# A change to a kernel

A Trainium2 kernel in raw Bass. Each change is traced through the code before it is run; then its result is given, and at the end why.

## The inputs

The reference program's inputs, by name, type and shape:

~~~text
x: float32 [64, 128, 256]
adj: int32 [64, 128, 128]
L0_gnn_Wq: float32 [256, 256]
L0_gnn_bq: float32 [256]
L0_gnn_Wk: float32 [256, 256]
L0_gnn_bk: float32 [256]
L0_gnn_Wv: float32 [256, 256]
L0_gnn_bv: float32 [256]
L0_gnn_Wo: float32 [256, 256]
L0_gnn_bo: float32 [256]
L0_gnn_gamma: float32 [256]
L0_gnn_beta: float32 [256]
L1_gnn_Wq: float32 [256, 256]
L1_gnn_bq: float32 [256]
L1_gnn_Wk: float32 [256, 256]
L1_gnn_bk: float32 [256]
L1_gnn_Wv: float32 [256, 256]
L1_gnn_bv: float32 [256]
L1_gnn_gamma: float32 [256]
L1_gnn_beta: float32 [256]
~~~

## The kernel

This version passes the check below. Parts that the changes do not touch are left out, as marked.

~~~python
from contextlib import ExitStack
import numpy as np
import concourse.bass as bass
from concourse import mybir
FP32 = mybir.dt.float32
F32R = mybir.dt.float32r
I32 = mybir.dt.int32
ALU = mybir.AluOpType
ACT = mybir.ActivationFunctionType
B, N, D, H = 64, 128, 256, 8
HD = D // H
G = 4
C = D // 128
T = 2 * N
PAIRS = B // 2
NUM_HOP = 4
ALPHA = 0.1
LN_EPS = 1e-05
SCALE = 1.0 / float(np.sqrt(HD))
MASKED = -1.0e30
BIG = 3.0e38
class Pair:
    def __init__(self, number):
        self.number = number
    def __add__(self, d):
        return Pair(self.number + d)
    def __sub__(self, d):
        return Pair(self.number - d)
    @property
    def parity(self):
        return self.number % 2
    @property
    def real(self):
        return 0 <= self.number < PAIRS
    @property
    def last_two(self):
        return PAIRS - 2 <= self.number < PAIRS
    def is_(self, number):
        return self.number == number
class Count:
    def __init__(self, sem, per):
        self.sem, self.per = sem, per
    def at(self, pair, j=None):
        j = self.per if j is None else j
        return max(0, self.per * pair.number + j)
class DmaCount:
    def __init__(self, sems):
        self.sems = sems
    def sem(self, pair):
        return self.sems[pair.parity]
    def at(self, pair):
        return 16 * max(0, pair.number // 2 + 1)
def two_layers(nc, x, x_t, adj, w, rows, cols, ident_d, out):
    ctx = ExitStack()
    with ctx:
        def sb(name, shape, dt=FP32):
            return ctx.enter_context(nc.sbuf_tensor(name, shape, dt))
        def bank(name, n=1):
            return ctx.enter_context(nc.psum_tensor(name, [128, 512 * n], FP32))
        def count(name, per=1):
            return Count(ctx.enter_context(nc.semaphore(name)), per)
        def sem(name):
            return ctx.enter_context(nc.semaphore(name))
        def over_bc(name):
            return [[[count(f"{name}{l}_{b}{c}") for c in range(C)] for b in range(2)] for l in range(2)]
        def over_j(name):
            return [count(f"{name}{j}") for j in range(NUM_HOP)]
        P0, P1 = Pair(0), Pair(1)
        Q, R = Pair(PAIRS - 2), Pair(PAIRS - 1)
        NW = 7
        w_raw = [sb(f"w_raw{i}", [128, C, D]) for i in range(4, NW)]
        w_hi = sb("w_hi", [128, NW, C, D], F32R)
        w_lo = sb("w_lo", [128, NW, C, D], F32R)
        NR, NC = 6, 7
        BO0, GA0, BE0, BV1, GA1, BE1 = range(NR)
        BQ0c, BK0c, BQ1c, BK1c, BV0c, BE0c, GA0c = range(NC)
        row = sb("row", [128, NR, D])
        col = sb("col", [128, NC, C])
        bq0s = sb("bq0s", [128, C])
        spread_col = sb("spread_col", [128, 2, C, 128])
        bo_row = sb("bo_row", [128, 1, D])
        r_row = sb("r_row", [128, 1, D])
        b1_col = sb("b1_col", [128, 2, C])
        ident = sb("ident", [128, 128])
        mhalf = sb("mhalf", [128, 2])
        xt_in = [sb(f"xt_in{i}", [128, C, T]) for i in range(2)]
        x_in = [sb(f"x_in{i}", [128, 2, D]) for i in range(2)]
        adj_in = [sb(f"adj_in{i}", [128, 2, N], I32) for i in range(2)]
        mask = [sb(f"mask{i}", [128, 2, N]) for i in range(2)]
        def raw(i):
            if i < 4:
                return pT1[1][:, i // 2, 4 * (i % 2):4 * (i % 2) + 4, :].rearrange("p (c o) n -> p c (o n)", c=C)
            return w_raw[i - 4][:, :, :]
        xh = [sb(f"xh{l}", [128, C, T], F32R) for l in range(2)]
        xl = [sb(f"xl{l}", [128, C, T], F32R) for l in range(2)]
        qT = [sb(f"qT{l}", [128, C, T]) for l in range(2)]
        kT = [sb(f"kT{l}", [128, C, T]) for l in range(2)]
        sm = [sb(f"sm{l}", [128, 2, H, N]) for l in range(2)]
        nmax = [sb(f"nmax{l}", [128, 2, H]) for l in range(2)]
        ex = [sb(f"ex{l}", [128, 2, H, N]) for l in range(2)]
        tot = [sb(f"tot{l}", [128, 2, H]) for l in range(2)]
        rec = [sb(f"rec{l}", [128, 2, H]) for l in range(2)]
        pr = [sb(f"pr{l}", [128, 2, H, N]) for l in range(2)]
        v0 = sb("v0", [128, 2, D])
        v1 = [sb("v1", [128, 2, D]), w_raw[1]]
        v = [[v0, v0], v1]
        z0s = [sb("z0s", [128, 2, D]), w_raw[0]]
        pT0 = sb("pT0", [128, 2, H, N])
        pT1 = [sb(f"pT1_{i}", [128, 2, H, N]) for i in range(2)]
        pT = [[pT0, pT0], pT1]
        bst = [sb(f"bst{l}", [128, 2, 6]) for l in range(2)]
        mv = [sb(f"mv{l}", [128, 2, 2]) for l in range(2)]
        ve = [sb(f"ve{l}", [128, 2]) for l in range(2)]
        rstd = [sb(f"rstd{l}", [128, 2]) for l in range(2)]
        oh = sb("oh", [128, 2 * C, N], F32R)
        ol = sb("ol", [128, 2 * C, N], F32R)
        xb = sb("xb", [128, 2, D])
        y0 = sb("y0", [128, 2, D])
        xn = [sb(f"xn{i}", [128, 2, D]) for i in range(2)]
        zf = [sb(f"zf{i}", [128, 2, D]) for i in range(4)]
        hT = [sb(f"hT{i}", [128, 2 * C, N]) for i in range(2)]
        z = [sb(f"z{i}", [128, 2, D]) for i in range(2)]
        y1 = [sb(f"y1_{i}", [128, 2, D]) for i in range(2)]
        o_t = [sb(f"o_t{i}", [128, 2, D]) for i in range(2)]
        psS = bank("psS", 4)
        F = [bank(f"psF{i}") for i in range(4)]
        ps_q = [F[0], F[3]]
        ps_k = [F[2], F[1]]
        ps_v = [F[0], F[2]]
        ps_T = [[[F[3], F[3]], [F[2], F[1]]],
                [[F[0], F[3]], [F[1], F[3]]]]
        ps_av, ps_wo, ps_x1 = F[1], F[1], F[1]
        ps_h = [F[0], F[3], F[2], F[2]]
        ps_u = [F[2], F[0], F[0], F[3]]
        ps_fold_bo, ps_fold = F[1], F[3]
        qr = [count(f"q{l}_ready", 2) for l in range(2)]
        kr = [count(f"k{l}_ready", 2) for l in range(2)]
        vr = [count(f"v{l}_ready", 2) for l in range(2)]
        sr = [count(f"s{l}_ready") for l in range(2)]
        tr = over_bc("pT_ready")
        avr = count("av_ready")
        wor = count("wo_ready", 2)
        x1r = count("x1T_ready")
        hr = over_j("hopT_ready")
        zr = over_j("hop_ready")
# ... lines 146 to 158 left out
        x1l_s = count("x1l_saved")
        y_s = count("y0_saved")
        bn_s = [count(f"bn{l}_done") for l in range(2)]
        ag_s = [count(f"aggr{l}_done") for l in range(2)]
        ve_s = [count(f"var_eps{l}_done") for l in range(2)]
        xn_s = [count(f"xn{b}_done") for b in range(2)]
        on_s = [count(f"out{b}_normed") for b in range(2)]
        z_s = over_j("hop_saved")
        pT_s = over_bc("pT_saved")
        xb_s = count("xb_done")
        pr_s = [[count(f"probs{l}_{b}_done") for b in range(2)] for l in range(2)]
        rstd_s = [count(f"rstd{l}_done") for l in range(2)]
        z0_s = count("z0s_done")
        xg_s = count("xn_scaled")
        xr_s = count("residual_done")
        zf_s = count("zf_done")
        og_s = count("out_scaled")
        o_s = count("out_done")
        xt_s = DmaCount([sem("xt_even"), sem("xt_odd")])
        adj_s = DmaCount([sem("adj_even"), sem("adj_odd")])
        x_s = DmaCount([sem("x_even"), sem("x_odd")])
        st_s = DmaCount([sem("store_even"), sem("store_odd")])
        w_in = [sem(f"w_in{i}") for i in range(NW)]
        row_in = sem("rows_in")
        col_in = sem("columns_in")
        id_in = sem("ident_in")
        wh_s = sem("w_hi_done")
        wl_s = sem("w_lo_done")
        bq_s = sem("bq0s_done")
        sc_s = sem("spread_col_done")
        mh_s = sem("mhalf_done")
        fold_r = sem("folds_ready")
        rr_s = sem("r_row_begun")
        fold_s = sem("folds_saved")
        scaled_s = [sem(f"last_scaled{b}") for b in range(2)]
        end_s = [sem(f"last_out{b}") for b in range(2)]
        block = ctx.enter_context(nc.Block())
        W_ORDER = (0, 1, 2, 3, 4, 5, 6)
        def turn(i):
            return W_ORDER.index(i) + 1
        def run(step, begin, end):
            for t in range(begin, end):
                step(Pair(t))
        def both(r):
            return r.broadcast_to([128, 2, D])
        def along(r):
            return r.unsqueeze(2).broadcast_to([128, C, T])
        @block.sync
        def _(sp):
            def load_xt(p):
                if p.real:
                    sp.wait_ge(xl_s.sem, xl_s.at(p - 2))
                    sp.dma_start(xt_in[p.parity][:, :, :], x_t[bass.ds(p.number, 1)].rearrange("a p c t -> (a p) c t")
                                 ).then_inc(xt_s.sem(p), 16)
            def load_adj(p):
                if p.real:
                    sp.wait_ge(mask_s.sem, mask_s.at(p - 2))
                    sp.dma_start(adj_in[p.parity][:, :, :], adj[bass.ds(p.number * 2, 2)].rearrange("b n m -> n b m")
                                 ).then_inc(adj_s.sem(p), 16)
            def load_x(p):
                if p.real:
                    sp.wait_ge(xb_s.sem, xb_s.at(p - 2))
                    sp.dma_start(x_in[p.parity][:, :, :], x[bass.ds(p.number * 2, 2)].rearrange("b n d -> n b d")
                                 ).then_inc(x_s.sem(p), 16)
            def load_w(i):
                sp.dma_start(raw(i), w[i].rearrange("(c p) o -> p c o", p=128)).then_inc(w_in[i], 16)
            def store(p):
                if p.last_two:
                    for b in range(2):
                        sp.wait_ge(end_s[b], p.number - Q.number + 1)
                        sp.dma_start(out[p.number * 2 + b], o_t[p.parity][:, b, :]).then_inc(st_s.sem(p), 16)
                elif p.real:
                    sp.wait_ge(o_s.sem, o_s.at(p))
                    sp.dma_start(out[bass.ds(p.number * 2, 2)].rearrange("b n d -> n b d"), o_t[p.parity][:, :, :]
                                 ).then_inc(st_s.sem(p), 16)
            load_xt(P0)
            load_w(W_ORDER[0])
            load_w(W_ORDER[1])
            sp.dma_start(col[:, :, :], cols).then_inc(col_in, 16)
            load_adj(P0)
            load_w(W_ORDER[2])
            sp.dma_start(ident[:, :], ident_d).then_inc(id_in, 16)
            load_xt(P1)
            load_w(3)
            load_adj(P1)
            load_x(P0)
            sp.dma_start(row[:, :, :], rows.partition_broadcast(128)).then_inc(row_in, 16)
            load_w(4)
            load_w(5)
            load_w(6)
            def step(t):
                load_xt(t + 2)
                store(t - 9)
                load_x(t + 1)
                load_adj(t + 2)
            run(step, 0, PAIRS + 9)
            for p in (Q, R):
                sp.wait_ge(st_s.sem(p), st_s.at(p) + 16)
        @block.tensor
        def _(pe):
            def free(*after):
                for saved, p in after:
                    if p.real:
                        pe.wait_ge(saved.sem, saved.at(p))
                        return
            def weight(p, i):
                if p.is_(0):
                    pe.wait_ge(wh_s, turn(i))
                    pe.wait_ge(wl_s, turn(i))
            def project_T(l, i, c, dst, done):
                for kc in range(C):
                    for n, (held, moved) in enumerate(((w_hi, xh[l]), (w_hi, xl[l]), (w_lo, xh[l]))):
                        last = nc.tensor.matmul(dst[:, c * T:(c + 1) * T], held[:, i, kc, c * 128:(c + 1) * 128],
                                                moved[:, kc, :], start=(n == 0 and kc == 0),
                                                stop=(n == 2 and kc == C - 1))
                last.then_inc(done.sem, 1)
            def project(x_p, b, i, dst, done):
                for kc in range(C):
                    for n, (held, moved) in enumerate(((x_p[0], w_hi), (x_p[0], w_lo), (x_p[1], w_hi))):
                        last = nc.tensor.matmul(dst[:, b * D:(b + 1) * D], held(kc), moved[:, i, kc, :],
                                                start=(n == 0 and kc == 0), stop=(n == 2 and kc == C - 1))
                last.then_inc(done.sem, 1)
            def x_ready(l, p):
                if l:
                    pe.wait_ge(x1h_s.sem, x1h_s.at(p))
                    pe.wait_ge(x1l_s.sem, x1l_s.at(p))
                else:
                    pe.wait_ge(xh_s.sem, xh_s.at(p))
                    pe.wait_ge(xl_s.sem, xl_s.at(p))
            def queries(l, c, p):
                if p.real:
                    x_ready(l, p)
                    weight(p, 4 * l)
                    project_T(l, 4 * l, c, ps_q[l], qr[l])
            def keys(l, c, p):
                if p.real:
                    x_ready(l, p)
                    weight(p, 4 * l + 1)
                    project_T(l, 4 * l + 1, c, ps_k[l], kr[l])
            def values(l, b, p):
                if p.real:
                    x_ready(l, p)
                    weight(p, 4 * l + 2)
                    project([lambda kc, m=m: m[:, kc, b * N:(b + 1) * N] for m in (xh[l], xl[l])], b, 4 * l + 2,
                            ps_v[l], vr[l])
            def scores(l, p):
                if p.real:
                    pe.wait_ge(q_s[l].sem, q_s[l].at(p))
                    pe.wait_ge(k_s[l].sem, k_s[l].at(p))
                    for b in range(2):
                        for c in range(C):
                            for g in range(G):
                                r = slice(32 * g, 32 * g + 32)
                                o = 512 * g + (b * C + c) * N
                                last = nc.tensor.matmul(psS[:, o:o + N], qT[l][r, c, b * N:(b + 1) * N],
                                                        kT[l][r, c, b * N:(b + 1) * N], start=True, stop=True)
                    last.then_inc(sr[l].sem, 1)
            def turn_probs(l, b, c, p):
                if p.real:
                    if p.is_(0):
                        pe.wait_ge(id_in, 16)
                    pe.wait_ge(pr_s[l][b].sem, pr_s[l][b].at(p))
                    for g in range(G):
                        last = nc.tensor.transpose(ps_T[l][b][c][:, g * N:(g + 1) * N], pr[l][:, b, G * c + g, :],
                                                   ident[:, :])
                    last.then_inc(tr[l][b][c].sem, 1)
            def spread(p_T, dst, src, done):
                for b in range(2):
                    for c in range(C):
                        for g in range(G):
                            h = G * c + g
                            o = b * D + c * N
                            last = nc.tensor.matmul(dst[32 * g:32 * g + 32, o:o + N], src[:, b, h * HD:(h + 1) * HD],
                                                    p_T[:, b, h, :], start=True, stop=True)
                last.then_inc(done.sem, 1)
            def attend(p):
                if p.real:
                    pe.wait_ge(v_s[0].sem, v_s[0].at(p))
                    for saved in pT_s[0][0] + pT_s[0][1]:
                        pe.wait_ge(saved.sem, saved.at(p))
                    spread(pT0, ps_av, v0, avr)
            def output(b, p):
                if p.real:
                    weight(p, 3)
                    pe.wait_ge(oh_s.sem, oh_s.at(p))
                    pe.wait_ge(ol_s.sem, ol_s.at(p))
                    project([lambda c, m=m: m[:, b * C + c, :] for m in (oh, ol)], b, 3, ps_wo, wor)
            def turn_x1(p):
                if p.real:
                    for b in range(2):
                        pe.wait_ge(xn_s[b].sem, xn_s[b].at(p))
                    for kc in range(C):
                        for b in range(2):
                            o = kc * T + b * N
                            last = nc.tensor.transpose(ps_x1[:, o:o + N], xn[p.parity][:, b, kc * 128:(kc + 1) * 128],
                                                       ident[:, :])
                    last.then_inc(x1r.sem, 1)
            def hop(j, p):
                if p.real:
                    if j:
                        pe.wait_ge(z_s[j - 1].sem, z_s[j - 1].at(p))
                    else:
                        pe.wait_ge(v_s[1].sem, v_s[1].at(p))
                        for saved in pT_s[1][0] + pT_s[1][1]:
                            pe.wait_ge(saved.sem, saved.at(p))
                    spread(pT1[p.parity], ps_h[j], z[p.parity] if j else v1[p.parity], hr[j])
            def turn_hop(j, p):
                if p.real:
                    pe.wait_ge(hT_s[j].sem, hT_s[j].at(p))
                    for b in range(2):
                        for c in range(C):
                            o = b * D + c * 128
                            last = nc.tensor.transpose(ps_u[j][:, o:o + 128], hT[p.parity][:, b * C + c, :], ident[:, :])
                    last.then_inc(zr[j].sem, 1)
            def folds():
                pe.wait_ge(sc_s, 1)
                for n, i in ((0, 3), (1, 6)):
                    pe.wait_ge(w_in[i], 16)
                    for kc in range(C):
                        last = nc.tensor.matmul((ps_fold_bo, ps_fold)[n][:, :D], spread_col[:, n, kc, :],
                                                raw(i)[:, kc, :], start=(kc == 0), stop=(kc == C - 1))
                    last.then_inc(fold_r, 1)
                for n, i in ((0, 4), (1, 5)):
                    pe.wait_ge(w_in[i], 16)
                    for c in range(C):
                        o = D + n * C + c
                        for kc in range(C):
                            last = nc.tensor.matmul(ps_fold[:, o:o + 1], raw(i)[:, kc, c * 128:(c + 1) * 128],
                                                    col[:, BE0c, kc:kc + 1], start=(kc == 0), stop=(kc == C - 1))
                last.then_inc(fold_r, 1)
            def begin():
# ... lines 390 to 881 left out
        def _(act):
            def round_w(i):
                act.wait_ge(w_in[i], 16)
                if i < 4:
                    nc.scalar.activation(w_hi[:, i, :, :], raw(i), ACT.Copy).then_inc(wh_s, 1)
                else:
                    for kc in range(C):
                        last = nc.scalar.activation(w_hi[:, i, kc, :], raw(i)[:, kc, :], ACT.Copy,
                                                    scale=col[:, GA0c, kc:kc + 1])
                    last.then_inc(wh_s, 1)
            def save_v(l, p):
                if p.real:
                    act.wait_ge(vr[l].sem, vr[l].at(p))
                    if l:
                        act.wait_ge(hr[0].sem, hr[0].at(p - 2))
                        act.wait_ge(z0_s.sem, z0_s.at(p - 2))
                    else:
                        act.wait_ge(avr.sem, avr.at(p - 1))
                    nc.scalar.activation(v[l][p.parity][:, :, :], ps_v[l][:, :].rearrange("p (b d) -> p b d", b=2), ACT.Copy
                                         ).then_inc(v_s[l].sem, 1)
            def split_hi(p):
                if p.real:
                    act.wait_ge(xt_s.sem(p), xt_s.at(p))
                    act.wait_ge(vr[0].sem, vr[0].at(p - 1))
                    nc.scalar.activation(xh[0][:, :, :], xt_in[p.parity][:, :, :], ACT.Copy).then_inc(xh_s.sem, 1)
            def exp_two(l, b, c, two, p, masked=False, turned=False):
                if p.real:
                    if turned:
                        act.wait_ge(pr_s[l][b].sem, pr_s[l][b].at(p - 1))
                    if masked:
                        act.wait_ge(mx[l][b][c].sem, mx[l][b][c].at(p))
                    for h in (G * c + 2 * two, G * c + 2 * two + 1):
                        e = nc.scalar.activation(ex[l][:, b, h, :], sm[l][:, b, h, :], ACT.Exp, scale=-1.0,
                                                 bias=nmax[l][:, b, h:h + 1], accum_out=tot[l][:, b, h:h + 1])
                    e.then_inc(exps[l][b].sem, 1)
            def save_pT(l, b, c, p):
                if p.real:
                    act.wait_ge(tr[l][b][c].sem, tr[l][b][c].at(p))
                    if l:
                        act.wait_ge(hr[NUM_HOP - 1].sem, hr[NUM_HOP - 1].at(p - 2))
                    else:
                        act.wait_ge(avr.sem, avr.at(p - 1))
                    nc.scalar.activation(pT[l][p.parity][:, b, G * c:G * c + G, :],
                                         ps_T[l][b][c][:, :].rearrange("p (g n) -> p g n", g=G), ACT.Copy
                                         ).then_inc(pT_s[l][b][c].sem, 1)
            def save_oh(p):
                if p.real:
                    act.wait_ge(avr.sem, avr.at(p))
                    act.wait_ge(wor.sem, wor.at(p - 1))
                    nc.scalar.activation(oh[:, :, :], ps_av[:, :].rearrange("p (a n) -> p a n", n=N), ACT.Copy
                                         ).then_inc(oh_s.sem, 1)
            def save_x1h(p):
                if p.real:
                    act.wait_ge(x1r.sem, x1r.at(p))
                    act.wait_ge(vr[1].sem, vr[1].at(p - 1))
                    nc.scalar.activation(xh[1][:, :, :], ps_x1[:, :].rearrange("p (c t) -> p c t", c=C), ACT.Copy
                                         ).then_inc(x1h_s.sem, 1)
            def save_hop(j, p):
                if p.real:
                    act.wait_ge(hr[j].sem, hr[j].at(p))
                    if j == 0:
                        act.wait_ge(zr[NUM_HOP - 1].sem, zr[NUM_HOP - 1].at(p - 2))
                    nc.scalar.activation(hT[p.parity][:, :, :], ps_h[j][:, :].rearrange("p (a n) -> p a n", n=N),
                                         ACT.Copy, scale=1.0 - ALPHA).then_inc(hT_s[j].sem, 1)
            for i in W_ORDER[:3]:
                round_w(i)
            def begin():
# ... lines 949 to 1011 left out
                save_pT(1, 0, 1, Pair(0))
                act.wait_ge(wh_s, NW)
                act.wait_ge(wl_s, NW)
                act.wait_ge(fold_r, 3)
                save_v(1, Pair(1))
# ... lines 1017 to 1042 left out
                exp_two(1, 0, 1, 1, Pair(2), masked=True, turned=True)
                act.wait_ge(wh_s, NW)
                act.wait_ge(wl_s, NW)
                act.wait_ge(fold_r, 3)
                save_pT(1, 0, 1, Pair(1))
                act.wait_ge(wh_s, NW)
                act.wait_ge(wl_s, NW)
                act.wait_ge(fold_r, 3)
                save_pT(1, 0, 0, Pair(1))
                exp_two(0, 0, 0, 0, Pair(4), masked=True, turned=True)
                exp_two(1, 1, 0, 1, Pair(2), masked=True, turned=True)
                exp_two(0, 0, 1, 1, Pair(4), masked=True)
                act.wait_ge(wh_s, NW)
                act.wait_ge(wl_s, NW)
                act.wait_ge(fold_r, 3)
                save_pT(1, 1, 1, Pair(1))
                act.wait_ge(wh_s, NW)
                act.wait_ge(wl_s, NW)
                act.wait_ge(fold_r, 3)
                save_pT(1, 1, 0, Pair(1))
# ... lines 1063 to 1226 left out
        def _(dve):
            def split_w(i):
                dve.wait_ge(wh_s, turn(i))
                if i < 4:
                    nc.vector.tensor_tensor(w_lo[:, i, :, :], raw(i), w_hi[:, i, :, :].bitcast(FP32),
                                            ALU.subtract).then_inc(wl_s, 1)
                else:
                    for kc in range(C):
                        last = nc.vector.scalar_tensor_tensor(
                            out=w_lo[:, i, kc, :], in0=raw(i)[:, kc, :], scalar=col[:, GA0c, kc:kc + 1],
                            in1=w_hi[:, i, kc, :].bitcast(FP32), op0=ALU.mult, op1=ALU.subtract)
                    last.then_inc(wl_s, 1)
            def split_hi(p):
                if p.real:
                    dve.wait_ge(xt_s.sem(p), xt_s.at(p))
                    dve.wait_ge(vr[0].sem, vr[0].at(p - 1))
                    nc.vector.tensor_copy(xh[0][:, :, :], xt_in[p.parity][:, :, :]).then_inc(xh_s.sem, 1)
            def split_lo(p):
                if p.real:
                    dve.wait_ge(xh_s.sem, xh_s.at(p))
                    nc.vector.tensor_tensor(xl[0][:, :, :], xt_in[p.parity][:, :, :], xh[0][:, :, :].bitcast(FP32),
                                            ALU.subtract).then_inc(xl_s.sem, 1)
            def make_mask(p, last=(1, 0)):
                if p.real:
                    dve.wait_ge(adj_s.sem(p), adj_s.at(p))
                    read = mx[1][last[0]][last[1]]
                    dve.wait_ge(read.sem, read.at(p - 2))
                    nc.vector.tensor_scalar(mask[p.parity][:, :, :], adj_in[p.parity][:, :, :], 0.0, MASKED,
                                            ALU.is_equal, ALU.mult).then_inc(mask_s.sem, 1)
            def save_q(l, p):
                if p.real:
# ... lines 1258 to 1262 left out
                    if l:
                        last = nc.vector.tensor_tensor(qT[l][:, :, :], raw, along(b1_col[:, 0, :]), ALU.add)
                    else:
                        last = nc.vector.scalar_tensor_tensor(out=qT[l][:, :, :], in0=raw, scalar=SCALE,
                                                              in1=along(bq0s[:, :]), op0=ALU.mult, op1=ALU.add)
                    last.then_inc(q_s[l].sem, 1)
            def save_k(l, p):
                if p.real:
                    if l and p.is_(0):
                        dve.wait_ge(fold_s, 3)
                    dve.wait_ge(kr[l].sem, kr[l].at(p))
                    dve.wait_ge(sr[l].sem, sr[l].at(p - 1))
                    nc.vector.tensor_tensor(kT[l][:, :, :], ps_k[l][:, :].rearrange("p (c t) -> p c t", c=C),
                                            along(b1_col[:, 1, :] if l else col[:, BK0c, :]), ALU.add
                                            ).then_inc(k_s[l].sem, 1)
            def mask_scores(l, b, c, p):
                if p.real:
                    dve.wait_ge(sr[l].sem, sr[l].at(p))
                    dve.wait_ge(mask_s.sem, mask_s.at(p))
                    dve.wait_ge(exps[l][b].sem, exps[l][b].at(p - 1))
                    for g in range(G):
                        h, o = G * c + g, 512 * g + (b * C + c) * N
                        last = nc.vector.tensor_tensor_reduce(
                            sm[l][:, b, h, :], psS[:, o:o + N], mask[p.parity][:, b, :], -1.0, BIG,
                            ALU.add, ALU.min, nmax[l][:, b, h:h + 1])
                    last.then_inc(mx[l][b][c].sem, 1)
            def reciprocals(l, b, p):
                if p.real:
                    dve.wait_ge(exps[l][b].sem, exps[l][b].at(p))
                    dve.wait_ge(pr_s[l][b].sem, pr_s[l][b].at(p - 1))
                    nc.vector.reciprocal(rec[l][:, b, :], tot[l][:, b, :]).then_inc(rec_s[l][b].sem, 1)
            def save_hop(j, p):
                if p.real:
                    dve.wait_ge(hr[j].sem, hr[j].at(p))
                    if j == 0:
                        dve.wait_ge(zr[NUM_HOP - 1].sem, zr[NUM_HOP - 1].at(p - 2))
                    nc.vector.tensor_scalar(hT[p.parity][:, :, :], ps_h[j][:, :].rearrange("p (a n) -> p a n", n=N),
                                            1.0 - ALPHA, None, ALU.mult).then_inc(hT_s[j].sem, 1)
            def save_ol(p):
                if p.real:
                    dve.wait_ge(oh_s.sem, oh_s.at(p))
                    dve.wait_ge(wor.sem, wor.at(p - 1))
                    nc.vector.tensor_tensor(ol[:, :, :], ps_av[:, :].rearrange("p (a n) -> p a n", n=N),
                                            oh[:, :, :].bitcast(FP32), ALU.subtract).then_inc(ol_s.sem, 1)
            def save_x1l(p):
                if p.real:
                    dve.wait_ge(x1h_s.sem, x1h_s.at(p))
                    dve.wait_ge(vr[1].sem, vr[1].at(p - 1))
                    nc.vector.tensor_tensor(xl[1][:, :, :], ps_x1[:, :].rearrange("p (c t) -> p c t", c=C),
                                            xh[1][:, :, :].bitcast(FP32), ALU.subtract).then_inc(x1l_s.sem, 1)
            def save_y(p):
                if p.real:
                    dve.wait_ge(wor.sem, wor.at(p))
                    dve.wait_ge(xb_s.sem, xb_s.at(p))
                    for used in xn_s:
                        dve.wait_ge(used.sem, used.at(p - 1))
                    nc.vector.tensor_tensor(y0[:, :, :], ps_wo[:, :].rearrange("p (b d) -> p b d", b=2), xb[:, :, :],
                                            ALU.add).then_inc(y_s.sem, 1)
            def statistics(l, p):
                if p.real:
                    if l:
                        dve.wait_ge(z_s[NUM_HOP - 1].sem, z_s[NUM_HOP - 1].at(p))
                    else:
                        dve.wait_ge(y_s.sem, y_s.at(p))
                    y = y1[p.parity] if l else y0
                    for b in range(2):
                        last = nc.vector.bn_stats(bst[l][:, b, :], y[:, b, :])
                    last.then_inc(bn_s[l].sem, 1)
            def aggregate(l, p):
                if p.real:
                    dve.wait_ge(bn_s[l].sem, bn_s[l].at(p))
                    for b in range(2):
                        if l and (p - 1).last_two:
                            dve.wait_ge(end_s[b], 1)
                        else:
                            used = (on_s if l else xn_s)[b]
                            dve.wait_ge(used.sem, used.at(p - 1))
                    for b in range(2):
                        last = nc.vector.bn_aggr(mv[l][:, b, :], bst[l][:, b, :])
                    last.then_inc(ag_s[l].sem, 1)
            def add_eps(l, p):
                if p.real:
                    dve.wait_ge(ag_s[l].sem, ag_s[l].at(p))
                    dve.wait_ge(rstd_s[l].sem, rstd_s[l].at(p - 1))
                    nc.vector.tensor_scalar(ve[l][:, :], mv[l][:, :, 1], LN_EPS, None, ALU.add).then_inc(ve_s[l].sem, 1)
            def normalise(l, b, p):
                if p.real and not (l and p.last_two):
                    dve.wait_ge(rstd_s[l].sem, rstd_s[l].at(p))
                    if l:
                        dve.wait_ge(st_s.sem(p), st_s.at(p - 2))
                        y, dst, done = y1[p.parity], o_t[p.parity], on_s[b]
                    else:
                        dve.wait_ge(x1r.sem, x1r.at(p - 2))
                        dve.wait_ge(xg_s.sem, xg_s.at(p - 2))
                        y, dst, done = y0, xn[p.parity], xn_s[b]
                    nc.vector.tensor_scalar(dst[:, b, :], y[:, b, :], mv[l][:, b, 0:1], rstd[l][:, b:b + 1],
                                            ALU.subtract, ALU.mult).then_inc(done.sem, 1)
            def finish(b, p):
                if p.last_two:
                    n = p.number - Q.number + 1
                    dve.wait_ge(rstd_s[1].sem, rstd_s[1].at(p))
                    dve.wait_ge(st_s.sem(p), st_s.at(p - 2))
                    nc.vector.scalar_tensor_tensor(out=o_t[p.parity][:, b, :], in0=y1[p.parity][:, b, :],
                                                   scalar=mv[1][:, b, 0:1], in1=row[:, GA1, :],
                                                   op0=ALU.subtract, op1=ALU.mult).then_inc(scaled_s[b], 1)
                    dve.wait_ge(scaled_s[b], n)
                    nc.vector.scalar_tensor_tensor(out=o_t[p.parity][:, b, :], in0=o_t[p.parity][:, b, :],
                                                   scalar=rstd[1][:, b:b + 1], in1=row[:, BE1, :],
                                                   op0=ALU.mult, op1=ALU.add).then_inc(end_s[b], 1)
            def add_hop(j, p):
                if p.real:
                    dve.wait_ge(zr[j].sem, zr[j].at(p))
                    if j == NUM_HOP - 1:
                        dve.wait_ge(zf_s.sem, zf_s.at(p))
                        for used in on_s:
                            dve.wait_ge(used.sem, used.at(p - 2))
                        dst, add = y1[p.parity], zf[p.number % 4]
                    else:
                        if j == 0:
                            dve.wait_ge(z0_s.sem, z0_s.at(p))
                            dve.wait_ge(hr[NUM_HOP - 1].sem, hr[NUM_HOP - 1].at(p - 2))
                        dst, add = z[p.parity], z0s[p.parity]
                    nc.vector.tensor_tensor(dst[:, :, :], ps_u[j][:, :].rearrange("p (b d) -> p b d", b=2), add[:, :, :],
                                            ALU.add).then_inc(z_s[j].sem, 1)
            def save_fold(n):
                dve.wait_ge(fold_r, 3 if n else 1)
                if n == 0:
                    dve.wait_ge(row_in, 16)
                    nc.vector.tensor_tensor(bo_row[:, 0, :], ps_fold_bo[:, :D], row[:, BO0, :], ALU.add
                                            ).then_inc(fold_s, 1)
                elif n == 1:
                    nc.vector.tensor_tensor(r_row[:, 0, :], ps_fold[:, :D], row[:, BE0, :], ALU.add
                                            ).then_inc(rr_s, 1)
                    dve.wait_ge(rr_s, 1)
                    nc.vector.tensor_tensor(r_row[:, 0, :], r_row[:, 0, :], row[:, BV1, :], ALU.add).then_inc(fold_s, 1)
                else:
                    nc.vector.tensor_tensor(b1_col[:, :, :], ps_fold[:, D:D + 2 * C].rearrange("p (w c) -> p w c", w=2),
                                            col[:, BQ1c:BK1c + 1, :], ALU.add).then_inc(fold_s, 1)
            split_hi(P0)
            split_lo(P0)
            split_w(W_ORDER[0])
            dve.wait_ge(col_in, 16)
            nc.vector.tensor_scalar(bq0s[:, :], col[:, BQ0c, :], SCALE, None, ALU.mult).then_inc(bq_s, 1)
            split_w(W_ORDER[1])
            split_w(W_ORDER[2])
            nc.vector.tensor_copy(spread_col[:, :, :, :], col[:, BV0c:BE0c + 1, :].unsqueeze(3).broadcast_to([128, 2, C, 128])
                                  ).then_inc(sc_s, 1)
            def begin():
# ... lines 1411 to 1432 left out
                save_ol(Pair(0))
                for i in range(4, NW):
                    split_w(i)
                save_y(Pair(0))
# ... lines 1437 to 1713 left out
            end()
        @block.gpsimd
        def _(pool):
            nc.gpsimd.memset(mhalf[:, :], -0.5).then_inc(mh_s, 1)
            pool.wait_ge(mh_s, 1)
            def probabilities(l, b, p):
                if p.real:
                    pool.wait_ge(rec_s[l][b].sem, rec_s[l][b].at(p))
                    pool.wait_ge(tr[l][b][0].sem, tr[l][b][0].at(p - 1))
                    pool.wait_ge(tr[l][b][1].sem, tr[l][b][1].at(p - 1))
                    nc.gpsimd.tensor_tensor(pr[l][:, b, :, :], ex[l][:, b, :, :],
                                            rec[l][:, b, :].unsqueeze(2).broadcast_to([128, H, N]), ALU.mult
                                            ).then_inc(pr_s[l][b].sem, 1)
            def inverse_root(l, p):
                if p.real:
                    pool.wait_ge(ve_s[l].sem, ve_s[l].at(p))
                    for b in range(2):
                        if l and (p - 1).last_two:
                            pool.wait_ge(end_s[b], 1)
                        else:
                            used = (on_s if l else xn_s)[b]
                            pool.wait_ge(used.sem, used.at(p - 1))
                    nc.gpsimd.tensor_tensor(rstd[l][:, :], ve[l][:, :], mhalf[:, :], ALU.pow).then_inc(rstd_s[l].sem, 1)
            def add_bias(p):
                if p.real:
                    if p.is_(0):
                        pool.wait_ge(fold_s, 1)
                    pool.wait_ge(x_s.sem(p), x_s.at(p))
                    pool.wait_ge(y_s.sem, y_s.at(p - 1))
                    nc.gpsimd.tensor_tensor(xb[:, :, :], x_in[p.parity][:, :, :], both(bo_row[:, :, :]), ALU.add
                                            ).then_inc(xb_s.sem, 1)
            def scale_residual(p):
                if p.real:
                    if p.is_(0):
                        pool.wait_ge(row_in, 16)
                    for b in range(2):
                        pool.wait_ge(xn_s[b].sem, xn_s[b].at(p))
                    pool.wait_ge(z_s[NUM_HOP - 1].sem, z_s[NUM_HOP - 1].at(p - 4))
                    nc.gpsimd.tensor_tensor(zf[p.number % 4][:, :, :], xn[p.parity][:, :, :], both(row[:, GA0:GA0 + 1, :]),
                                            ALU.mult).then_inc(xg_s.sem, 1)
            def shift_residual(p):
                if p.real:
                    if p.is_(0):
                        pool.wait_ge(fold_s, 2)
                    pool.wait_ge(xg_s.sem, xg_s.at(p))
                    nc.gpsimd.tensor_tensor(zf[p.number % 4][:, :, :], zf[p.number % 4][:, :, :], both(r_row[:, :, :]), ALU.add
                                            ).then_inc(xr_s.sem, 1)
            def restart_term(p):
                if p.real:
                    pool.wait_ge(v_s[1].sem, v_s[1].at(p))
                    pool.wait_ge(z_s[NUM_HOP - 2].sem, z_s[NUM_HOP - 2].at(p - 2))
                    pool.wait_ge(zf_s.sem, zf_s.at(p - 2))
                    nc.gpsimd.tensor_scalar(z0s[p.parity][:, :, :], v1[p.parity][:, :, :], ALPHA, 0.0, ALU.mult, ALU.add
                                            ).then_inc(z0_s.sem, 1)
            def last_term(p):
                if p.real:
                    pool.wait_ge(z0_s.sem, z0_s.at(p))
                    pool.wait_ge(xr_s.sem, xr_s.at(p))
                    nc.gpsimd.tensor_tensor(zf[p.number % 4][:, :, :], z0s[p.parity][:, :, :], zf[p.number % 4][:, :, :], ALU.add
                                            ).then_inc(zf_s.sem, 1)
            def scale_out(p):
                if p.real and not p.last_two:
                    for b in range(2):
                        pool.wait_ge(on_s[b].sem, on_s[b].at(p))
                    nc.gpsimd.tensor_tensor(o_t[p.parity][:, :, :], o_t[p.parity][:, :, :], both(row[:, GA1:GA1 + 1, :]),
                                            ALU.mult).then_inc(og_s.sem, 1)
            def shift_out(p):
                if p.real and not p.last_two:
                    pool.wait_ge(og_s.sem, og_s.at(p))
                    nc.gpsimd.tensor_tensor(o_t[p.parity][:, :, :], o_t[p.parity][:, :, :], both(row[:, BE1:BE1 + 1, :]),
                                            ALU.add).then_inc(o_s.sem, 1)
            def begin():
                add_bias(Pair(0))
                probabilities(0, 0, Pair(0))
                probabilities(0, 1, Pair(0))
                add_bias(Pair(1))
                inverse_root(0, Pair(0))
                scale_residual(Pair(0))
                probabilities(0, 1, Pair(1))
                probabilities(0, 0, Pair(1))
                inverse_root(0, Pair(1))
                probabilities(0, 0, Pair(2))
                restart_term(Pair(0))
                probabilities(0, 1, Pair(2))
                add_bias(Pair(2))
                shift_residual(Pair(0))
                probabilities(1, 0, Pair(0))
                probabilities(1, 1, Pair(0))
                add_bias(Pair(3))
                pool.wait_ge(wh_s, NW)
                pool.wait_ge(wl_s, NW)
                pool.wait_ge(fold_r, 3)
                restart_term(Pair(1))
                inverse_root(0, Pair(2))
                probabilities(0, 0, Pair(3))
                probabilities(0, 1, Pair(3))
                scale_residual(Pair(1))
                last_term(Pair(0))
                probabilities(1, 0, Pair(1))
                scale_residual(Pair(2))
                probabilities(1, 1, Pair(1))
                shift_residual(Pair(1))
                last_term(Pair(1))
                shift_residual(Pair(2))
                inverse_root(0, Pair(3))
                probabilities(0, 0, Pair(4))
                add_bias(Pair(4))
                probabilities(0, 1, Pair(4))
                probabilities(1, 0, Pair(2))
                scale_residual(Pair(3))
                restart_term(Pair(2))
                probabilities(1, 1, Pair(2))
                inverse_root(0, Pair(4))
                probabilities(1, 0, Pair(3))
                add_bias(Pair(5))
                probabilities(0, 0, Pair(5))
                last_term(Pair(2))
                probabilities(0, 1, Pair(5))
                probabilities(1, 1, Pair(3))
                scale_residual(Pair(4))
                shift_residual(Pair(3))
# ... lines 1835 to 1901 left out
def kernel(**inputs):
    from concourse import bacc
    from concourse.bass_utils import run_bass_kernel_spmd
    def arr(name):
        return np.ascontiguousarray(inputs[name])
    x = arr("x")
    x_t = np.ascontiguousarray(x.reshape(PAIRS, T, C, 128).transpose(0, 3, 2, 1))
# ... lines 1909 to 1919 left out
    aps = [nc.dram_tensor(k, a.shape, mybir.dt.from_np(a.dtype), kind="ExternalInput").ap()
           for k, a in arrays.items()]
    out = nc.dram_tensor("out", (B, N, D), FP32, kind="ExternalOutput").ap()
# ... lines 1923 to 1926 left out
~~~

## The check

Each version is built for the chip and then run in the instruction-level simulator with its race detector on. The run must end, and the outputs must be finite and agree with the reference within bounds. A version can fail by a data race, a semaphore race, a deadlock, NaN or inf, wrong values, a read of memory that it has not written, or a refusal by the build. The simulator fills memory that was never written with NaN and refuses most reads of bytes that still belong to an earlier tile.

## Change 1, to the kernel above

~~~diff
--- before.py
+++ after.py
@@ -69,8 +69,8 @@
         Q, R = Pair(PAIRS - 2), Pair(PAIRS - 1)
         NW = 7
         w_raw = [sb(f"w_raw{i}", [128, C, D]) for i in range(4, NW)]
-        w_hi = sb("w_hi", [128, NW, C, D], F32R)
-        w_lo = sb("w_lo", [128, NW, C, D], F32R)
+        w_hl = sb("w_hl", [128, 2, NW, C, D], F32R)
+        w_hi, w_lo = w_hl[:, 0], w_hl[:, 1]
         NR, NC = 6, 7
         BO0, GA0, BE0, BV1, GA1, BE1 = range(NR)
         BQ0c, BK0c, BQ1c, BK1c, BV0c, BE0c, GA0c = range(NC)
@@ -91,8 +91,8 @@
             if i < 4:
                 return pT1[1][:, i // 2, 4 * (i % 2):4 * (i % 2) + 4, :].rearrange("p (c o) n -> p c (o n)", c=C)
             return w_raw[i - 4][:, :, :]
-        xh = [sb(f"xh{l}", [128, C, T], F32R) for l in range(2)]
-        xl = [sb(f"xl{l}", [128, C, T], F32R) for l in range(2)]
+        xhl = [sb(f"xhl{l}", [128, 2, C, T], F32R) for l in range(2)]
+        xh, xl = [m[:, 0] for m in xhl], [m[:, 1] for m in xhl]
         qT = [sb(f"qT{l}", [128, C, T]) for l in range(2)]
         kT = [sb(f"kT{l}", [128, C, T]) for l in range(2)]
         sm = [sb(f"sm{l}", [128, 2, H, N]) for l in range(2)]
@@ -265,18 +265,23 @@
                 if p.is_(0):
                     pe.wait_ge(wh_s, turn(i))
                     pe.wait_ge(wl_s, turn(i))
+            def twice(o):
+                return o.unsqueeze(1).broadcast_to([128, 2, o.shape[1]])
             def project_T(l, i, c, dst, done):
+                o, m = dst[:, c * T:(c + 1) * T], slice(c * 128, (c + 1) * 128)
                 for kc in range(C):
-                    for n, (held, moved) in enumerate(((w_hi, xh[l]), (w_hi, xl[l]), (w_lo, xh[l]))):
-                        last = nc.tensor.matmul(dst[:, c * T:(c + 1) * T], held[:, i, kc, c * 128:(c + 1) * 128],
-                                                moved[:, kc, :], start=(n == 0 and kc == 0),
-                                                stop=(n == 2 and kc == C - 1))
+                    nc.tensor.matmul(o, w_lo[:, i, kc, m], xh[l][:, kc, :], start=(kc == 0), stop=False)
+                for kc in range(C):
+                    last = nc.tensor.matmul(twice(o), w_hi[:, i, kc, m], xhl[l][:, :, kc, :], start=False,
+                                            stop=(kc == C - 1))
                 last.then_inc(done.sem, 1)
             def project(x_p, b, i, dst, done):
+                o = dst[:, b * D:(b + 1) * D]
                 for kc in range(C):
-                    for n, (held, moved) in enumerate(((x_p[0], w_hi), (x_p[0], w_lo), (x_p[1], w_hi))):
-                        last = nc.tensor.matmul(dst[:, b * D:(b + 1) * D], held(kc), moved[:, i, kc, :],
-                                                start=(n == 0 and kc == 0), stop=(n == 2 and kc == C - 1))
+                    nc.tensor.matmul(o, x_p[1](kc), w_hi[:, i, kc, :], start=(kc == 0), stop=False)
+                for kc in range(C):
+                    last = nc.tensor.matmul(twice(o), x_p[0](kc), w_hl[:, :, i, kc, :], start=False,
+                                            stop=(kc == C - 1))
                 last.then_inc(done.sem, 1)
             def x_ready(l, p):
                 if l:
~~~

### Trace

1. The diff by hunk.
   - Hunk 1: `w_hi` and `w_lo` become views of one SBUF tensor `w_hl`, [128, 2, NW, C, D] in F32R.
   - Hunk 2: `xh[l]` and `xl[l]` become views of `xhl[l]`, [128, 2, C, T].
   - Hunk 3: adds `twice(o)`, a step-0 view of a PSUM range, and rewrites `project_T` and `project` from six matmuls each to four. These write `ps_q`, `ps_k`, `ps_v` and `ps_wo`. No semaphore line or increment count changes.

2. Space and indices of hunk 1. The old tensors took 7·2·256·4 = 14336 bytes per partition each; the new one takes 28672. Growth is zero. `w_hl[:, 0]` is [128, 7, 2, 256], so `w_hi[:, i, kc, m]` still names weight i, chunk kc. The largest offset is 3584 + 6·512 + 256 + 255 = 7167, the last element of the row.

3. Who writes the new names? `round_w` writes `w_hi[:, i, :, :]`, which is `w_hl[:, 0, i]`. `split_w` writes `w_lo[:, i, :, :]`, which is `w_hl[:, 1, i]`. Both still write an F32R view, and `w_hi[:, i, :, :].bitcast(FP32)` keeps its 4-byte element size. For pair 0, `weight` waits `wh_s` and `wl_s` for `turn(i)`. With i = 2 that is 3 and 3, which covers both halves that `w_hl[:, :, 2, kc, :]` reads.

4. Does that strided read touch weight 3 while the ScalarE rounds it? For i = 2, kc = 0 the two runs are elements 1024–1279 and 4608–4863. Weight 3's high half is at 1536–2047 and its low half at 5120–5631. The runs share no byte with either. Only the gap between the runs passes over those bytes, and a gap is not an access.

5. Hunk 2. Each old tensor was 2·256·4 = 2048 bytes per partition; `xhl[l]` is 4096. `split_hi` and `save_x1h` write index 0; `split_lo` and `save_x1l` write index 1. `x_ready` waits for both saves of the same pair before every projection. The overwrite waits remain: `split_hi` waits `vr[0].at(p - 1)`. At pair 1 that is 2, reached only when both `values` projections of pair 0 have completed. Each projection's increment is on its last matmul, and the Trainium skill's TensorE page says that matmuls complete in program order. So earlier readers of `xhl` have finished too. The query and key projections need their place in `begin` and `step`, partly left out, but no issue order above the helper level changes.

6. The algebra of `project_T`. The first loop adds w_lo·x_hi for kc = 0, 1. The second holds w_hi and streams `xhl[l][:, :, kc, :]`, that is x_hi for 256 columns and then x_lo for 256. The intended sum is lo·hi + hi·hi + hi·lo, the old three terms. In `project`, x_lo·w_hi comes first, then x_hi against `w_hl[:, :, i, kc, :]`. The terms are the same; only the fp32 order changes. For `output`, `oh` and `ol` stay separate stationary operands, as intended.

7. Operand sizes. The moving pattern is [128, 2, 256], 512 columns, exactly the limit. Its pair step is 512 elements for x and 3584 for weights, both within 16 bits. The output `twice(o)` is [128, 2, 256] with steps 0 and 1. It names 256 distinct fp32 elements in one 2 KiB bank, each twice. No printed line or stated limit refuses a step of 0 on a matmul output, though a refusal is not excluded.

8. Written bits, traced for `project_T` with c = 0. `start=True` falls on the w_lo matmul at kc = 0; it clears the bank's bits and sets those of columns 0–255. At kc = 1, w_lo adds. At the doubled matmul all 256 bits are set, so `start=False` means add. For c = 1 the new start clears the bits of columns 0–255 but leaves their finished data. Columns 256–511 then run the same way. All doubled matmuls therefore meet set bits, so bit state is not the fault.

9. Does one doubled matmul add both visits to an element? Let S be the partial sum before it, A the hi·hi column n, and E the cross-term column n. The access pattern reaches column n at stream positions n and n + 256. If each visit reads the current PSUM value, the result is S + A + E. If the instruction reads its destination once, adds the result and writes it back, the later visit replaces the earlier one, giving S + E.

10. What rule settles that? The skill's PSUM page describes the add element by element, "the current instruction output element to the destination PSUM element", which favours S + A + E on the array. It gives no case of one instruction naming an element twice. The DMA page tells of lost additions for a repeated destination, but that concerns another engine. No semaphore can stand between the two visits, because they belong to one instruction. The question stays open for an execution that reads the whole destination before writing.

11. The effect if the first visit is lost. Since x_hi and w_hi come first in the stream, the lost term A is the main product. For kc = 0 and kc = 1 only cross terms of rounding size remain. `ps_q` would hold about w_lo·x_hi + w_hi·x_lo, and the scores would be nearly bias only. `ps_v` and `ps_wo` lose their main products too. All stay finite: the softmax still has mask and maximum, and layer norm still adds `LN_EPS`. The failure would be values far from the reference, in every pair.

12. Neighbours and waits. The increment stays on `last`, the kc = 1 doubled matmul, the final one of its group in both helpers. `qr`, `kr`, `vr` and `wor` therefore still count two per pair, and `save_v` cannot read before all four matmuls are done. The removed matmuls carried no wait. Two TensorE accesses to one bank stay in one queue with full-row tiles, so no bank conflict between engines is added.

13. Weighing. Storage, names, semaphores, algebra and moving size all close. The riskiest access is `nc.tensor.matmul(twice(o), ...)`, whose step-0 output must accumulate onto itself within one instruction. Nothing printed closes that. Element-by-element accumulation would let the version pass; a gathered read-add-write loses the main product from the first pair. Refusal of the overlapping output is a smaller possibility. The forecast leans narrowly towards finite but wrong values.

Verdict before the run: it gives wrong values (chance of passing: 44 in 100).

### Result

The version was refused by the build.

~~~text
AssertionError: Matmult output 0 (psF0): the access pattern [[512, 128], [0, 2], [1, 256]] ([step, count] pairs, steps in elements) names some elements more than once. No semaphore wait can go between two writes of one instruction, and bass does not define which of them stays (an accumulating DMA loses additions). Name each element once, or split the instruction into several, each waiting for the one before to complete.
  line 883, in _: begin()
  line 395, in begin: queries(0, 0, Pair(0))
  line 297, in queries: project_T(l, 4 * l, c, ps_q[l], qr[l])
  line 275, in project_T: last = nc.tensor.matmul(twice(o), w_hi[:, i, kc, m], xhl[l][:, :, kc, :], start=False,
~~~

## Why change 1 failed

Another version passed the same check. Against the failing version (the hunks that bear on the fault; 7 others are left out):

~~~diff
--- before.py
+++ after.py
@@ -69,8 +69,8 @@
         Q, R = Pair(PAIRS - 2), Pair(PAIRS - 1)
         NW = 7
         w_raw = [sb(f"w_raw{i}", [128, C, D]) for i in range(4, NW)]
-        w_hl = sb("w_hl", [128, 2, NW, C, D], F32R)
-        w_hi, w_lo = w_hl[:, 0], w_hl[:, 1]
+        w_hi = sb("w_hi", [128, NW, C, D], F32R)
+        w_lo = sb("w_lo", [128, NW, C, D], F32R)
         NR, NC = 6, 7
         BO0, GA0, BE0, BV1, GA1, BE1 = range(NR)
         BQ0c, BK0c, BQ1c, BK1c, BV0c, BE0c, GA0c = range(NC)
@@ -91,8 +91,8 @@
             if i < 4:
                 return pT1[1][:, i // 2, 4 * (i % 2):4 * (i % 2) + 4, :].rearrange("p (c o) n -> p c (o n)", c=C)
             return w_raw[i - 4][:, :, :]
-        xhl = [sb(f"xhl{l}", [128, 2, C, T], F32R) for l in range(2)]
-        xh, xl = [m[:, 0] for m in xhl], [m[:, 1] for m in xhl]
+        xh = [sb(f"xh{l}", [128, C, T], F32R) for l in range(2)]
+        xl = [sb(f"xl{l}", [128, C, T], F32R) for l in range(2)]
         qT = [sb(f"qT{l}", [128, C, T]) for l in range(2)]
         kT = [sb(f"kT{l}", [128, C, T]) for l in range(2)]
         sm = [sb(f"sm{l}", [128, 2, H, N]) for l in range(2)]
@@ -252,10 +252,13 @@
                 load_x(t + 1)
                 load_adj(t + 2)
             run(step, 0, PAIRS + 9)
+            for p in (Q - 2, Q - 1):
+                sp.wait_ge(st_s.sem(p), st_s.at(p))
             for p in (Q, R):
                 sp.wait_ge(st_s.sem(p), st_s.at(p) + 16)
         @block.tensor
         def _(pe):
+            parts = ((0, 0), (0, 1), (1, 0))
             def free(*after):
                 for saved, p in after:
                     if p.real:
@@ -265,23 +268,20 @@
                 if p.is_(0):
                     pe.wait_ge(wh_s, turn(i))
                     pe.wait_ge(wl_s, turn(i))
-            def twice(o):
-                return o.unsqueeze(1).broadcast_to([128, 2, o.shape[1]])
             def project_T(l, i, c, dst, done):
-                o, m = dst[:, c * T:(c + 1) * T], slice(c * 128, (c + 1) * 128)
-                for kc in range(C):
-                    nc.tensor.matmul(o, w_lo[:, i, kc, m], xh[l][:, kc, :], start=(kc == 0), stop=False)
-                for kc in range(C):
-                    last = nc.tensor.matmul(twice(o), w_hi[:, i, kc, m], xhl[l][:, :, kc, :], start=False,
-                                            stop=(kc == C - 1))
+                x_p, w_p = (xh[l], xl[l]), (w_hi, w_lo)
+                for n, (a, e) in enumerate(parts):
+                    for kc in range(C):
+                        last = nc.tensor.matmul(dst[:, c * T:(c + 1) * T], w_p[e][:, i, kc, c * 128:(c + 1) * 128],
+                                                x_p[a][:, kc, :], start=(n == 0 and kc == 0),
+                                                stop=(n == 2 and kc == C - 1))
                 last.then_inc(done.sem, 1)
             def project(x_p, b, i, dst, done):
-                o = dst[:, b * D:(b + 1) * D]
-                for kc in range(C):
-                    nc.tensor.matmul(o, x_p[1](kc), w_hi[:, i, kc, :], start=(kc == 0), stop=False)
-                for kc in range(C):
-                    last = nc.tensor.matmul(twice(o), x_p[0](kc), w_hl[:, :, i, kc, :], start=False,
-                                            stop=(kc == C - 1))
+                w_p = (w_hi, w_lo)
+                for n, (a, e) in enumerate(parts):
+                    for kc in range(C):
+                        last = nc.tensor.matmul(dst[:, b * D:(b + 1) * D], x_p[a](kc), w_p[e][:, i, kc, :],
+                                                start=(n == 0 and kc == 0), stop=(n == 2 and kc == C - 1))
                 last.then_inc(done.sem, 1)
             def x_ready(l, p):
                 if l:
~~~

The build stops at the first query projection, `queries(0, 0, Pair(0))`, on `nc.tensor.matmul(twice(o), w_hi[:, i, kc, m], xhl[l][:, :, kc, :], start=False, ...)`. The helper `twice` returns `o.unsqueeze(1).broadcast_to([128, 2, o.shape[1]])`. With `c = 0`, `o` is 256 columns of `psF0`, so the output pattern is `[[512, 128], [0, 2], [1, 256]]`.

The step of 0 with count 2 makes each partition receive 512 writes into 256 distinct elements. The change relied on the second visit adding to the first inside one instruction.

The rule that decides is the message's: no semaphore wait can go between two writes of one instruction, and which of them stays is not defined, so each element must be named once. The trace's own step 10 cites the DMA page's parallel rule; the PSUM page speaks of separate matmuls adding and gives no case of one matmul naming an element twice.

The passing version drops `twice`. It loops over `parts = ((0, 0), (0, 1), (1, 0))` and issues a separate matmul into `dst[:, c * T:(c + 1) * T]` or `dst[:, b * D:(b + 1) * D]` for each term and `kc`. The three products are added by six matmuls again, each naming an element once, so the cause is cured rather than the check silenced. Separate `w_hi`/`w_lo` and `xh`/`xl` tensors return because no doubled read needs them joined.

On a chip. The build refuses this version, so no program exists and nothing reaches a chip.

The trace in hindsight. Step 13 went wrong. Step 7 wrote out the very pattern, steps 0 and 1 with each of 256 elements named twice, and then said "No printed line or stated limit refuses a step of 0 on a matmul output". That was true of what was printed, and the same sentence kept a refusal open, but step 13 ranked a refusal a smaller possibility and forecast wrong values.

Steps 9 to 11 then argued over S + A + E against S + E, an arithmetic that no run reaches. Step 10 set aside the DMA page's rule on a destination named more than once because it "concerns another engine", although its reason, that no wait can go between two writes of one DMA, is the one step 10 itself gave for this matmul. `twice` on the output, beside that reason, was enough to rank refusal first.

Step 11's forecast of wrong values is not run. The sums in steps 2 to 5 and 8 recount correctly, and the storage and semaphore steps stand, save for one sentence of step 4: the gap between the runs passes over weight 3's high half alone, since its low half, 5120–5631, lies past the second run.

To carry over. When a change broadcasts an instruction's output, multiply the counts and compare with the distinct elements; if any element is named twice, expect the build to refuse it, since no wait can part the two writes, before asking what value would result.
